# A change to a kernel

A Trainium2 kernel in raw Bass. Each change is traced through the code before it is run; then its result is given, and at the end why.

## The inputs

From the reference program:

~~~python
kernel_name = 'mk_recurrent_d1_jaxref_r4_6bab86'
~~~

The reference program's inputs, by name, type and shape:

~~~text
L0_attn_x: float32 [2, 2048, 256]
L0_attn_in_proj_w: float32 [1024, 256]
L0_attn_conv_w: float32 [512, 4]
L0_attn_conv_b: float32 [512]
L0_attn_x_proj_w: float32 [48, 512]
L0_attn_dt_proj_w: float32 [512, 16]
L0_attn_dt_proj_b: float32 [512]
L0_attn_A_log: float32 [512, 16]
L0_attn_D: float32 [512]
L0_attn_out_proj_w: float32 [256, 512]
L0_attn_mlp_w1: float32 [1024, 256]
L0_attn_mlp_w2: float32 [256, 1024]
L0_ffn_gate_w: float32 [256, 8]
L0_ffn_gate_b: float32 [8]
L0_ffn_w1: float32 [8, 256, 1024]
L0_ffn_b1: float32 [8, 1024]
L0_ffn_w2: float32 [8, 1024, 256]
L0_ffn_b2: float32 [8, 256]
~~~

## The kernel

This version passes the check below. Parts that the changes do not touch are left out, as marked.

~~~python
from contextlib import ExitStack
import concourse.bass as bass
from concourse import mybir
F32 = mybir.dt.float32
I32 = mybir.dt.int32
ALU = mybir.AluOpType
ACT = mybir.ActivationFunctionType
AX_X = mybir.AxisListType.X
P = 128
BATCH, SEQ, DM = 2, 2048, 256
DI = 2 * DM
NS = 16
RK = 16
XD = RK + 2 * NS
TAPS = 4
NE, HID = 8, 1024
BT = 512
NB = BATCH * SEQ // BT
NT = BT // P
AT = NB * NT
KC = DM // P
DC = DI // P
HC = HID // P
SLOTS = 256
TILES = (2 * BATCH * SEQ + NE * (SLOTS - 1)) // SLOTS
ZTILES = TILES + 1
LN_EPS = 1e-5
RMS_EPS = 1.1920929e-07
P_CONVW = 0
P_CONVB = P_CONVW + DC * TAPS
P_DTB = P_CONVB + DC
P_D = P_DTB + DC
P_ALOG = P_D + DC
P_GATE = P_ALOG + NS * DC
P_XPROJ = P_GATE + KC * NE
P_END = P_XPROJ + DC * XD
W1_COLS = KC * HID + HC
A_USES = ["TR0", "TR1", "IN0", "IN1", "IN2", "IN3", "XD0", "XD1", "DT0", "DT1", "DT2", "DT3"]
C_USES = (["Z%d" % c for c in range(DC)] + ["OUT0", "OUT1", "T10", "T11"]
          + [w % q for q in range(2) for w in ("M1%d0", "M1%d1", "M1%d2", "M1%d3", "M2%d0", "M2%d1")])
M_USES = ["UP0", "UP1", "UP2", "UP3", "MT", "DN0", "DN1"]
PRE_AC = NB * KC
PRE_M = 4
PER_BODY = 6
FIRST_BODY = 1
assert PER_BODY * (NB - 1 - FIRST_BODY) < TILES <= PER_BODY * (NB - FIRST_BODY)
assert PRE_AC % 2 == 0 and len(A_USES) % 2 == 0 and len(C_USES) % 2 == 0 and PER_BODY * len(M_USES) % 2 == 0
A_WORK = (["LOADX", "XR", "TR0", "TR1", "HALO", "IN0", "IN1", "IN2", "CV0", "IN3", "SL0", "CV1", "SL1", "CV2",
           "SL2", "CV3", "SL3", "HKEEP", "XD0", "XD1", "BOUT", "DT0", "DT1", "DT2", "DT3", "SP", "DT", "DTU"])
C_WORK = (["LOADN"] + ["Z%d" % c for c in range(DC)]
          + ["OUT0", "OUT1", "RMS", "NORM", "T10", "T11"]
          + [w % q for q in range(2) for w in ("M1%d0", "M1%d1", "M1%d2", "M1%d3", "M2%d0", "M2%d1")] + ["STORE"])
M_WORK = ["UP0", "UP1", "UP2", "UP3", "MT", "DN0", "DN1", "NEXT"]
COST = {"UP": 4, "MT": 1, "DN": 8, "TR": 1, "IN": 4, "XD": 4, "DT": 2, "Z": 4, "OU": 8, "T1": 1,
        "M1": 4, "M2": 8}
def cost(name):
    if name in ("DT", "DTU"):
        return 0
    return COST.get(name[:2], COST.get(name[:1], 0))
def spread(work, first, last, wait):
    total = sum(cost(w) + wait for w in work)
    slots, before = {}, 0
    for w in work:
        slots.setdefault(first + int(before * (last - first) / total), []).append(w)
        before += cost(w) + wait
    return slots
def fill(work, n, others, limit):
    work = list(work)
    total = sum(cost(w) for w, t in work) + sum(others)
    slots, done = {}, 0
    for i in range(n):
        done += others[i]
        slots[i] = []
        while work and (i == n - 1 or (done + cost(work[0][0]) / 2 < total * (i + 1) / n
                                       and sum(cost(w) > 0 for w, t in slots[i]) < limit)):
            done += cost(work[0][0])
            slots[i].append(work.pop(0))
    return slots
C_END, C_WAIT = 42, 3
A_START, A_END, A_WAIT = 38, 63, 3
LIMIT = 2
OWN_DBU = (3,)
OWN_HC = (3,)
LATER = {"act": {"M": 1, "C": 1, "A": 1}, "dve": {"Y": 3, "M": 1, "C": 1, "A": 1}, "pool": {"Y": 2}}
def schedule(with_c, with_a, tiles, later):
    n = NS * DC
    work = {"C": spread(C_WORK, 5, C_END, C_WAIT) if with_c else {}, "A": spread(A_WORK, A_START, A_END, A_WAIT) if with_a else {}}
    work["M"] = fill([(w, t) for t in range(tiles) for w in M_WORK], n,
                     [sum(cost(w) for k in "CA" for w in work[k].get(i, [])) for i in range(n)], LIMIT)
    order = []
    for i in range(n + 2):
        if i < n:
            order.append(("S", "SCAN", (i // DC, i % DC)))
        for kind in ("Y", "M", "C", "A"):
            j = i - later.get(kind, 0)
            if kind == "Y" and i < n:
                order.append(("Y", "ADD", (j // DC, j % DC)))
            elif kind == "M":
                order += [("M", w, t) for w, t in work["M"].get(j, [])]
            elif kind in ("C", "A"):
                order += [(kind, w, None) for w in work[kind].get(j, [])]
        if i % DC == DC - 1 and i < n:
            order.append(("S", "KEEP", (i // DC, None)))
    return order
def mamba_moe(nc, x, params, weights, w_dt, moe1, moe2, moe_b2, gate_b, mlp, out, bc_rows, xn_rows, s_rows,
              slot_x, slot_y):
    with ExitStack() as ctx:
        def sb(name, shape, dtype=F32):
            return ctx.enter_context(nc.sbuf_tensor(name, shape, dtype))
        def sem(name):
            return ctx.enter_context(nc.semaphore(name))
# ... lines 112 to 132 left out
        xa = sb("xa", [P, NT, DM])
        x1 = sb("x1", [P, NT, DM])
        xrT = sb("xrT", [P, 2, KC, BT])
        xpad = sb("xpad", [P, DC, TAPS - 1 + BT])
        x1T = xpad[:, 0:KC, 0:BT]
        xc = sb("xc", [P, 2, DC, BT])
        dt = sb("dt", [P, 2, DC, BT])
        dtu = sb("dtu", [P, 2, DC, BT])
        xdT = sb("xdT", [XD, BT])
# ... lines 142 to 147 left out
        dbu = sb("dbu", [P, DC, BT])
# ... lines 149 to 156 left out
        croot = sb("croot", [P, NT])
        slots = sb("slots", [P, 2, AT], I32)
# ... lines 159 to 166 left out
        AE = AT * NE
# ... lines 168 to 171 left out
        EARLY, GATEB, RED, CNT, COUNTS, NTILE, ENDS, BASE, STEPS, TI, EF = 0, 64, 72, 104, 112, 240, 248, 256, 264, 280, 328
# ... lines 173 to 183 left out
        zeros = dtu[:, :, :, :].rearrange("p b c t -> p (b c t)")[:, 0:2048]
        gy = dt[:, :, :, :].rearrange("p b c t -> p (b c t)").rearrange("p (b k t d) -> p b k t d", b=2, k=2, t=NT)
        sx = dtu[:, :, :, :].rearrange("p b c t -> p (b c t)").rearrange("p (b k t d) -> p b k t d", b=2, k=2, t=NT)
        decay = ctx.enter_context(nc.psum_tensor("decay", [P, DC, BT], F32))
        ac = ctx.enter_context(nc.psum_tensor("ac", [P, 2, 512], F32))
        mo = ctx.enter_context(nc.psum_tensor("mo", [P, 2, 512], F32))
        params_in = sem("params_in")
        wm_in = sem("wm_in")
        consts = sem("consts")
        aside = sem("aside")
        ac_full = [sem("ac_full0"), sem("ac_full1")]
        ac_free = [sem("ac_free0"), sem("ac_free1")]
        mo_full = [sem("mo_full0"), sem("mo_full1")]
        mo_free = [sem("mo_free0"), sem("mo_free1")]
# ... lines 198 to 217 left out
        softplus = sem("softplus")
# ... lines 219 to 228 left out
        scanned = sem("scanned")
# ... lines 230 to 254 left out
        s_t = s_rows.rearrange("(m p t) d -> m p (t d)", p=P, t=NT)
        slot_x_t = slot_x.rearrange("(i p r) d -> i p (r d)", p=P, r=2)
        slot_y_t = slot_y.rearrange("(i p r) d -> i p (r d)", p=P, r=2)
        def flat3(ap):
            return ap.rearrange("p t d -> p (t d)")
        def before_a(m):
            if isinstance(m, int) and m == 0:
                return PRE_AC // 2
            return m * ((len(A_USES) + len(C_USES)) // 2) + (PRE_AC - len(C_USES)) // 2
        def before_c(m):
            last = isinstance(m, int) and m == NB - 1
            a_uses = NB * len(A_USES) // 2 if last else (m + 2) * (len(A_USES) // 2)
            return a_uses + m * (len(C_USES) // 2) + PRE_AC // 2
        def before_m(n):
            return (n - FIRST_BODY) * (PER_BODY * len(M_USES) // 2) + PRE_M // 2
        def wait_formed(eng, own, sems, m, s, chunks):
            for sem_, made in ((sems[0], [c for c in range(DC) if c not in own]), (sems[1], list(own))):
                wanted = [i for i, c in enumerate(made) if c in chunks]
                if wanted:
                    if len(chunks) > 1 and sem_ is sems[1]:
                        apart(eng)
                    eng.wait_ge(sem_, m * (NS * len(made)) + (s * len(made) + wanted[-1] + 1))
        def wait_dbu(eng, m, s, chunks):
            wait_formed(eng, OWN_DBU, (dbu_ready, own_dbu_ready), m, s, chunks)
        def wait_hc(eng, m, s, chunks):
            wait_formed(eng, OWN_HC, (hc_ready, own_hc_ready), m, s, chunks)
        def full(eng, sems, before, u):
            eng.wait_ge(sems[u % 2], before + (u // 2 + 1))
        def free(eng, sems, before, u):
            eng.wait_ge(sems[u % 2], before + (u // 2 + 1))
        def read_out(eng, sems, before, u):
            eng.wait_ge(sems[u % 2], before + (u // 2 + 2))
        def apart(eng):
            eng.sem_inc(aside, 1)
        def walk(eng, do, later={}):
            def body(n, p, with_c, with_a, tiles):
                for kind, name, i in schedule(with_c, with_a, tiles, later):
                    if kind == "S":
                        do(kind, name, i, n, p)
                    elif kind == "Y" and i[0] >= 0:
                        do(kind, name, i, n, p)
                    elif kind == "Y" and with_c:
                        do(kind, name, (NS + i[0], i[1]), n - 1, 1 - p)
                    elif kind == "C":
                        do(kind, name, i, n - 1, 1 - p)
                    elif kind == "A":
                        do(kind, name, i, n + 1, 1 - p)
                    elif kind == "M":
                        do(kind, name, i, n, p)
            for name in A_WORK:
                do("A", name, None, 0, 0)
            body(0, 0, False, True, 0)
            do("M", "START", None, 0, 0)
            with eng.Fori(0, (NB - 2) // 2) as i:
                body(i * 2 + 1, 1, True, True, PER_BODY)
                body(i * 2 + 2, 0, True, True, PER_BODY)
            body(NB - 1, 1, True, False, TILES - PER_BODY * (NB - 1 - FIRST_BODY))
            for k in range(NS * DC - later.get("Y", 0), NS * DC):
                do("Y", "ADD", (k // DC, k % DC), NB - 1, 1)
            for name in C_WORK:
                do("C", name, None, NB - 1, 1)
        CONSTS = 14
        STATS = 2 * NB + 5
        AE = AT * NE
        neg_a = par[:, P_ALOG:P_ALOG + NS * DC]
        def x_dst(g):
            return xn_all[:, g * NT:(g + 1) * NT, :]
        def is_last_tile(m, i):
            return int(isinstance(m, int) and (m - FIRST_BODY) * PER_BODY + i == TILES - 1)
        def store(sp, g):
            sp.wait_ge(d_ready, g + 1)
            sp.dma_start(out_t[g // 2, g % 2], sx[:, g % 2, 0]).then_inc(stored[g % 2], 16)
        def finish(dve, g):
            b = g % 2
            dve.wait_ge(d_gate, g + 1)
            dve.wait_ge(sx_in[b], 32 * (g // 2 + 1))
            nc.vector.tensor_tensor(sx[:, b, 0], sx[:, b, 0], gy[:, b, 0], ALU.mult).then_inc(d_prod, 1)
            dve.wait_ge(d_prod, g + 1)
            nc.vector.tensor_tensor(sx[:, b, 0], sx[:, b, 0], sx[:, b, 1], ALU.add).then_inc(d_ready, 1)
        block = ctx.enter_context(nc.Block())
        @block.sync
        def _(sp):
# ... lines 337 to 353 left out
            def load_first(i):
                apart(sp)
                e = sp.value_load(eid[0:1, bass.ds(i, 1)], min_val=0, max_val=NE - 1)
                sp.dma_start(w1[:, :], moe1[bass.ds(e, 1)].rearrange("a p n -> p (a n)")).then_inc(w1_in, 16)
            def load_second(i):
                apart(sp)
                e = sp.value_load(eid[0:1, bass.ds(i, 1)], min_val=0, max_val=NE - 1)
                sp.dma_start(w2[:, :, :].rearrange("p k n -> p (k n)"),
                             moe2[bass.ds(e, 1)].rearrange("a p n -> p (a n)")).then_inc(w2_in, 16)
                sp.dma_start(b2row[:, :], moe_b2[bass.ds(e, 1)]).then_inc(w2_in, 16)
            def load_rows(i, slot):
                sp.dma_start(xs[:, slot, :, :].rearrange("p r d -> p (r d)"),
                             slot_x_t[bass.ds(i, 1)].rearrange("a p n -> p (a n)")).then_inc(xs_in[slot], 16)
            def load_b(m, s):
                sp.dma_start(bb[:, s % 2, :], bc_rows[bass.ds(m * (2 * NS) + s, 1), :].rearrange("a t -> (a t)")
                             .partition_broadcast(P)).then_inc(bb_in[s % 2], 16)
            def load_c(m, s):
                if s >= 2 or not (isinstance(m, int) and m == 0):
                    wait_hc(sp, m, s - 2, range(DC))
                    apart(sp)
                sp.dma_start(cb[:, s % 2, :], bc_rows[bass.ds(m * (2 * NS) + (NS + s), 1), :].rearrange("a t -> (a t)")
                             .partition_broadcast(P)).then_inc(cb_in[s % 2], 16)
            def do(kind, name, i, m, p):
# ... lines 377 to 393 left out
                        apart(sp)
                        load_b(m, s + 1)
                elif kind == "A" and name == "LOADX":
                    if isinstance(m, int) and m == 1:
                        full(sp, ac_full, before_a(0), A_USES.index("TR1"))
                    elif not isinstance(m, int):
                        full(sp, ac_full, before_c(m - 2), C_USES.index("T11"))
                    sp.dma_start(flat3(xa[:, :, :]), xn_t[bass.ds(m, 1)].rearrange("a p n -> p (a n)")).then_inc(xa_in, 16)
                elif kind == "C" and name == "LOADN":
                    sp.wait_ge(s_out, m * 16 + 16)
                    if isinstance(m, int) is False or m == 0:
                        sp.wait_ge(routed, 2)
                    sp.dma_start(flat3(x1[:, :, :]), xn_t[bass.ds(m, 1)].rearrange("a p n -> p (a n)")).then_inc(x1_in, 16)
                elif kind == "C" and name == "STORE":
                    read_out(sp, ac_free, before_c(m), C_USES.index("M210"))
                    read_out(sp, ac_free, before_c(m), C_USES.index("M211"))
                    sp.dma_start(s_t[bass.ds(m, 1)].rearrange("a p n -> p (a n)"), flat3(x1[:, :, :])).then_inc(s_out, 16)
                elif kind == "M":
                    if name == "START":
# ... lines 413 to 447 left out
            def iota(dst, pattern, cm=0):
                nc.gpsimd.iota(dst, pattern, base=0, channel_multiplier=cm,
                               allow_small_or_imprecise_dtypes=True).then_inc(consts, 1)
# ... lines 451 to 469 left out
            def scatter(j):
                for k in range(2):
                    pool.indirect_dma_start(
                        out=slot_x, out_offset=bass.IndirectOffsetOnAxis(ap=slots[:, k, j:j + 1], axis=0),
                        in_=xn_all[:, j, :], in_offset=None).then_inc(scattered, 16)
# ... lines 475 to 518 left out
        def _(act):
            act.wait_ge(params_in, 64)
            nc.scalar.activation(neg_a, neg_a, ACT.Exp).then_inc(neg_a_ready, 1)
            act.wait_ge(neg_a_ready, 1)
            nc.scalar.mul(neg_a, neg_a, -1.0).then_inc(neg_a_ready, 1)
            act.wait_ge(stats, STATS)
            nc.scalar.activation(roots[:, :, :], roots[:, :, :], ACT.Sqrt).then_inc(ln_root, 1)
            for g in range(NB):
                for k in range(KC):
                    u = g * KC + k
                    full(act, ac_full, 0, u)
                    nc.scalar.copy(xrT[:, g % 2, k, :], ac[:, u % 2, :]).then_inc(ac_free[u % 2], 1)
            act.wait_ge(router, 3)
            nc.scalar.activation(lg, lg, ACT.Exp).then_inc(router_exp, 1)
            def do(kind, name, i, m, p):
                if kind == "S" and name == "SCAN":
                    s, c = i
                    if s == 0 and c == 0:
                        act.wait_ge(dt_ready, m + 1)
                        act.wait_ge(neg_a_ready, 2)
                    act.wait_ge(scanned, m * (NS * DC) + (s * DC + c + 1))
                    nc.scalar.activation(decay[:, c, :], dt[:, p, c, :], ACT.Exp,
                                         scale=par[:, P_ALOG + s * DC + c:P_ALOG + s * DC + c + 1]).then_inc(decay_ready, 1)
                elif kind == "A":
                    b = before_a(m)
                    if name[:2] == "TR":
                        k = int(name[2])
                        u = A_USES.index(name)
                        full(act, ac_full, b, u)
                        nc.scalar.copy(xrT[:, p, k, :], ac[:, u % 2, :]).then_inc(ac_free[u % 2], 1)
                    elif name[:2] == "IN":
                        c = int(name[2])
                        u = A_USES.index(name)
                        full(act, ac_full, b, u)
                        nc.scalar.copy(xpad[:, c, TAPS - 1:], ac[:, u % 2, :]).then_inc(ac_free[u % 2], 1)
                    elif name[:2] == "CV":
                        c = int(name[2])
                        act.wait_ge(conv, m * (DC * TAPS) + (c + 1) * TAPS)
                        nc.scalar.activation(dtu[:, p, c, :], xc[:, p, c, :], ACT.Tanh).then_inc(tanh_c, 1)
                    elif name[:2] == "XD":
                        q = int(name[2])
                        u = A_USES.index(name)
                        if q == 0 and not (isinstance(m, int) and m == 0):
                            act.wait_ge(b_out, m * 16)
                        full(act, ac_full, b, u)
                        nc.scalar.copy(xdT[:, q * 256:q * 256 + 256], ac[0:XD, u % 2, 0:256]).then_inc(ac_free[u % 2], 1)
                    elif name == "BOUT":
                        read_out(act, ac_free, b, A_USES.index("XD0"))
                        read_out(act, ac_free, b, A_USES.index("XD1"))
                        act.dma_start(bc_rows[bass.ds(m * (2 * NS), 2 * NS), :], xdT[RK:XD, :]).then_inc(b_out, 16)
                    elif name[:2] == "DT" and len(name) == 3 and name[2] != "U":
                        c = int(name[2])
                        u = A_USES.index(name)
                        full(act, ac_full, b, u)
                        bias = par[:, P_DTB + c:P_DTB + c + 1]
                        nc.scalar.activation(dt[:, p, c, :], ac[:, u % 2, :], ACT.Abs, bias=bias).then_inc(softplus, 1)
                        nc.scalar.activation(dtu[:, p, c, :], ac[:, u % 2, :], ACT.Relu,
                                             bias=bias).then_inc(ac_free[u % 2], 1)
                    elif name == "SP":
                        act.wait_ge(softplus, m * (DC + 1) + DC)
                        nc.scalar.activation(dt[:, p, :, :], dt[:, p, :, :], ACT.Exp, scale=-1.0).then_inc(softplus, 1)
                        act.wait_ge(softplus, m * (DC + 1) + (DC + 1))
                        nc.scalar.activation(dt[:, p, :, :], dt[:, p, :, :], ACT.Ln, bias=1.0).then_inc(ln_done, 1)
                elif kind == "C":
                    b = before_c(m)
                    if name[0] == "Z":
                        u = C_USES.index(name)
                        full(act, ac_full, b, u)
                        nc.scalar.activation(th[:, u % 2, :], ac[:, u % 2, :], ACT.Tanh, scale=0.5).then_inc(z_tanh, 1)
                    elif name == "RMS":
                        act.wait_ge(rms, m * 6 + 6)
                        nc.scalar.activation(croot[:, :], croot[:, :], ACT.Sqrt).then_inc(c_root, 1)
                    elif name[:2] == "T1":
                        u = C_USES.index(name)
                        full(act, ac_full, b, u)
                        nc.scalar.copy(x1T[:, int(name[2]), :], ac[:, u % 2, :]).then_inc(ac_free[u % 2], 1)
                    elif name[:2] == "M1":
                        u = C_USES.index(name)
                        full(act, ac_full, b, u)
                        nc.scalar.activation(th[:, u % 2, :], ac[:, u % 2, :], ACT.Tanh, scale=0.5).then_inc(m_tanh, 1)
                elif kind == "M":
                    if name == "START":
                        for r in range(2):
                            full(act, mo_full, 0, 2 + r)
                            nc.scalar.copy(xsT[:, :, r:SLOTS:2], mo[:, r, 0:KC * P].rearrange("p (k t) -> p k t", k=KC)
                                           ).then_inc(mo_free[r], 1)
                        return
                    b = before_m(m)
                    if name[:2] == "UP":
# ... lines 608 to 610 left out
                        for j in range(2):
                            hc = 2 * pair + j
                            last = nc.scalar.activation(hid[:, 0, hc, :], mo[:, u % 2, j * SLOTS:(j + 1) * SLOTS],
                                                        ACT.Relu, bias=w1[:, KC * HID + hc:KC * HID + hc + 1])
                        last.then_inc(mo_free[u % 2], 1)
                    elif name == "MT":
                        u = i * len(M_USES) + M_USES.index(name)
# ... lines 618 to 620 left out
                        nc.scalar.copy(xsT[:, :, :].rearrange("p k (t r) -> p k r t", r=2),
                                       mo[:, u % 2, :].rearrange("p (k r t) -> p k r t", k=KC, r=2)).then_inc(mo_free[u % 2], 1)
                    elif name[:2] == "DN":
                        r = int(name[2])
# ... lines 625 to 644 left out
        def _(pe):
            pe.wait_ge(params_in, 64)
            pe.wait_ge(consts, CONSTS)
            for g in range(NB):
                pe.wait_ge(xn_ready, g * NT + NT)
                for k in range(KC):
                    u = g * KC + k
                    free(pe, ac_free, 0, u)
                    for j in range(NT):
                        last = pe.transpose(ac[:, u % 2, j * P:j * P + P], xn_all[:, g * NT + j, k * P:k * P + P], ident[:, :])
                    last.then_inc(ac_full[u % 2], 1)
                for k in range(KC):
                    read_out(pe, ac_free, 0, g * KC + k)
# ... lines 658 to 665 left out
            pe.matmul(mo[:, 1, AE:2 * AE], ones[:, :], sel, start=True, stop=True).then_inc(mo_full[1], 1)
            def products(dst, lhs, rhs, n):
                for k in range(n):
                    last = pe.matmul(dst, lhs(k), rhs(k), start=(k == 0), stop=(k == n - 1))
                return last
            def transposes(dst, pieces):
                for j, src in enumerate(pieces):
                    last = pe.transpose(dst[:, j * P:j * P + P], src, ident[:, :])
                return last
            def do(kind, name, i, m, p):
                if kind == "A" and name in A_USES:
                    u = A_USES.index(name)
                    b = before_a(m)
                    dst = ac[:, u % 2, :]
                    if name[:2] == "TR":
                        k = int(name[2])
                        if k == 0:
                            pe.wait_ge(xr_ready, m + 1)
                        free(pe, ac_free, b, u)
                        last = transposes(dst, [xa[:, j, k * P:k * P + P] for j in range(NT)])
                    elif name[:2] == "IN":
                        c = int(name[2])
                        if c == 0:
                            read_out(pe, ac_free, b, A_USES.index("TR0"))
                            read_out(pe, ac_free, b, A_USES.index("TR1"))
                        free(pe, ac_free, b, u)
                        last = products(dst, lambda k: w_in[:, k, c * P:c * P + P], lambda k: xrT[:, p, k, :], KC)
                    elif name[:2] == "XD":
                        q = int(name[2])
                        if q == 0:
                            pe.wait_ge(xc_ready, m * DC + DC)
                        free(pe, ac_free, b, u)
                        last = products(dst[0:XD, 0:256], lambda c: par[:, P_XPROJ + c * XD:P_XPROJ + c * XD + XD],
                                        lambda c: xc[:, p, c, q * 256:q * 256 + 256], DC)
                    else:
                        c = int(name[2])
                        if c == 0:
                            read_out(pe, ac_free, b, A_USES.index("XD0"))
                            read_out(pe, ac_free, b, A_USES.index("XD1"))
                        free(pe, ac_free, b, u)
                        last = pe.matmul(dst, wdt[:, c * P:c * P + P], xdT[0:RK, :], start=True, stop=True)
                    last.then_inc(ac_full[u % 2], 1)
                elif kind == "C" and name in C_USES:
                    u = C_USES.index(name)
                    b = before_c(m)
# ... lines 711 to 724 left out
                    elif name[:2] == "T1":
                        k = int(name[2])
                        if k == 0:
                            pe.wait_ge(x1r_ready, m + 1)
                        free(pe, ac_free, b, u)
                        last = transposes(dst, [xa[:, j, k * P:k * P + P] for j in range(NT)])
                    elif name[:2] == "M1":
                        q, pair = int(name[2]), int(name[3])
                        if q == 0 and pair == 0:
# ... lines 734 to 737 left out
                        for r in range(2):
                            hc = 2 * pair + r
                            last = products(dst[:, r * 256:r * 256 + 256], lambda k: wm1[:, k, hc * P:hc * P + P],
                                            lambda k: x1T[:, k, q * 256:q * 256 + 256], KC)
                    else:
                        q, r = int(name[2]), int(name[3])
                        if r == 0:
# ... lines 745 to 747 left out
                        last = products(dst[:, 0:DM], lambda k: hid[:, 1, k, r * P:r * P + P], lambda k: wm2[:, k, :], HC)
                    last.then_inc(ac_full[u % 2], 1)
                elif kind == "M":
                    if name == "START":
# ... lines 752 to 798 left out
            walk(pe, do)
        @block.vector
        def _(dve):
            for s_, v in ((ac_free[0], 1), (ac_free[1], 1), (mo_free[0], 1), (mo_free[1], 1), (scanned, DC),
                          (y_added, 2), (s_out, 16), (ys_out[0], 16), (ys_out[1], 16)):
                dve.sem_inc(s_, v)
            dve.wait_ge(params_in, 64)
            dve.wait_ge(consts, CONSTS)
            nc.vector.tensor_scalar(par[:, P_CONVW:P_DTB], par[:, P_CONVW:P_DTB], 0.5, None, ALU.mult).then_inc(halved, 1)
            for g in range(NB):
                dve.wait_ge(x_in[g], 16)
# ... lines 810 to 817 left out
            dve.wait_ge(stats, n)
            nc.vector.tensor_scalar(ms[:, :], mv[:, :, 1], LN_EPS, None, ALU.add).then_inc(stats, 1)
            dve.wait_ge(stats, n + 1)
            nc.vector.reciprocal(roots[:, 0, :], ms[:, :]).then_inc(stats, 1)
            dve.wait_ge(stats, n + 2)
            nc.vector.tensor_tensor(ms[:, :], mv[:, :, 1], roots[:, 0, :], ALU.mult).then_inc(stats, 1)
            dve.wait_ge(stats, n + 3)
            nc.vector.tensor_scalar(ms[:, :], ms[:, :], RMS_EPS, None, ALU.add).then_inc(stats, 1)
            dve.wait_ge(stats, n + 4)
            nc.vector.reciprocal(roots[:, 1, :], ms[:, :]).then_inc(stats, 1)
# ... lines 828 to 832 left out
            def step(ins):
                done[0] += 1
                ins.then_inc(router, 1)
                dve.wait_ge(router, done[0])
            def by_te(a):
                return a.rearrange("p (t e) -> p t e", e=NE)
            def over_e(a, n=AT):
                return a.rearrange("p (t a) -> p t a", a=1).broadcast_to([P, n, NE])
            def over_t(a, n=AT):
                return a.rearrange("p (a e) -> p a e", a=1).broadcast_to([P, n, NE])
# ... lines 843 to 901 left out
            def do(kind, name, i, m, p):
                if kind == "S" and name == "SCAN":
# ... lines 904 to 909 left out
                        apart(dve)
                    dve.wait_ge(decay_ready, m * (NS * DC) + (s * DC + c + 1))
                    wait_dbu(dve, m, s, (c,))
                    nc.vector.tensor_tensor_scan(h[:, s % 2, c, :], decay[:, c, :], dbu[:, c, :],
                                                 carry[:, p, s * DC + c:s * DC + c + 1], ALU.mult, ALU.add
                                                 ).then_inc(scanned, 1)
                    if c + 1 in OWN_DBU:
                        if s == 0 and c + 1 == OWN_DBU[0]:
                            dve.wait_ge(dtu_ready, m + 1)
                            apart(dve)
                        if c + 1 == OWN_DBU[0]:
                            dve.wait_ge(bb_in[s % 2], m * (NS * 8) + (s // 2 * 16 + 16))
                            apart(dve)
                        dve.wait_ge(scanned, m * (NS * DC) + (s * DC + c + 2))
                        nc.vector.tensor_tensor(dbu[:, c + 1, :], dtu[:, p, c + 1, :], bb[:, s % 2, :],
                                                ALU.mult).then_inc(own_dbu_ready, 1)
                elif kind == "S":
                    s = i[0]
                    dve.wait_ge(scanned, m * (NS * DC) + (s * DC + DC + DC))
                    nc.vector.tensor_copy(carry[:, p, s * DC:s * DC + DC], h[:, s % 2, :, BT - 1]).then_inc(carried, 1)
                elif kind == "Y":
                    s, c = i
# ... lines 932 to 939 left out
                    if c + 1 in OWN_HC:
                        if c + 1 == OWN_HC[0]:
                            dve.wait_ge(cb_in[s % 2], m * (NS * 8) + (s // 2 * 16 + 16))
                            apart(dve)
                        dve.wait_ge(scanned, m * (NS * DC) + (s * DC + c + 2 + DC))
                        apart(dve)
                        dve.wait_ge(y_added, m * (NS * DC) + (s * DC + c + 2))
                        nc.vector.tensor_tensor(hxc[:, (c + 1) % 2, :], h[:, s % 2, c + 1, :], cb[:, s % 2, :],
                                                ALU.mult).then_inc(own_hc_ready, 1)
                elif kind == "A":
# ... lines 950 to 956 left out
                    elif name == "HALO":
                        if not isinstance(m, int) or m >= 2:
                            dve.wait_ge(halo_kept, m)
                        nc.vector.tensor_copy(xpad[:, :, 0:TAPS - 1], halo[:, p, :, :]).then_inc(halo_in, 1)
                    elif name[:2] == "CV":
                        c = int(name[2])
                        read_out(dve, ac_free, b, A_USES.index("IN%d" % c))
                        if c == 0:
                            dve.wait_ge(halo_in, m + 1)
                            dve.wait_ge(halved, 1)
                        w = [par[:, P_CONVW + c * TAPS + k:P_CONVW + c * TAPS + k + 1] for k in range(TAPS)]
                        nc.vector.tensor_scalar(xc[:, p, c, :], xpad[:, c, 0:BT], w[0], par[:, P_CONVB + c:P_CONVB + c + 1],
                                                ALU.mult, ALU.add).then_inc(conv, 1)
                        for k in range(1, TAPS):
                            dve.wait_ge(conv, m * (DC * TAPS) + (c * TAPS + k))
                            nc.vector.scalar_tensor_tensor(out=xc[:, p, c, :], in0=xpad[:, c, k:k + BT], scalar=w[k],
                                                           in1=xc[:, p, c, :], op0=ALU.mult, op1=ALU.add).then_inc(conv, 1)
# ... lines 974 to 978 left out
                    elif name == "HKEEP":
                        nc.vector.tensor_copy(halo[:, p, :, :], xpad[:, :, BT:BT + TAPS - 1]).then_inc(halo_kept, 1)
                    elif name == "DT":
                        dve.wait_ge(ln_done, m + 1)
                        nc.vector.tensor_tensor(dt[:, p, :, :], dt[:, p, :, :], dtu[:, p, :, :], ALU.add).then_inc(dt_ready, 1)
                    elif name == "DTU":
                        dve.wait_ge(dt_ready, m + 1)
                        nc.vector.tensor_tensor(dtu[:, p, :, :], dt[:, p, :, :], xc[:, p, :, :], ALU.mult).then_inc(dtu_ready, 1)
                elif kind == "C":
                    b = before_c(m)
                    if name[0] == "Z":
# ... lines 990 to 992 left out
                        nc.vector.scalar_tensor_tensor(out=th[:, u % 2, :], in0=th[:, u % 2, :], scalar=1.0,
                                                       in1=ac[:, u % 2, :], op0=ALU.add, op1=ALU.mult).then_inc(z_silu, 1)
                        dve.wait_ge(z_silu, m * DC + (c + 1))
                        dve.wait_ge(y_added, m * (NS * DC) + ((NS - 1) * DC + c + 1 + 2))
# ... lines 997 to 1008 left out
                    elif name == "RMS":
# ... lines 1010 to 1023 left out
                        dve.wait_ge(rms, m * 6 + 4)
                        nc.vector.tensor_scalar(cms[:, :], cms[:, :], RMS_EPS, None, ALU.add).then_inc(rms, 1)
                        dve.wait_ge(rms, m * 6 + 5)
                        nc.vector.reciprocal(croot[:, :], cms[:, :]).then_inc(rms, 1)
                    elif name == "NORM":
                        dve.wait_ge(c_root, m + 1)
                        for t in range(NT):
                            last = nc.vector.tensor_scalar(xa[:, t, :], x1[:, t, :], croot[:, t:t + 1], None, ALU.mult)
                        last.then_inc(x1r_ready, 1)
                    elif name[:2] == "M1":
                        q, pair = int(name[2]), int(name[3])
# ... lines 1035 to 1038 left out
                        nc.vector.scalar_tensor_tensor(
                            out=hid[:, 1, 2 * pair:2 * pair + 2, :].rearrange("p r t -> p (r t)"), in0=th[:, u % 2, :],
                            scalar=1.0, in1=ac[:, u % 2, :], op0=ALU.add, op1=ALU.mult).then_inc(ac_free[u % 2], 1)
                    elif name[:2] == "M2":
                        q, r = int(name[2]), int(name[3])
# ... lines 1044 to 1061 left out
def kernel(**inputs):
# ... lines 1063 to 1065 left out
    def a(name):
        return np.asarray(inputs[name])
    def rows(m):
        k = m.shape[0] // P
        return m.reshape(k, P, -1).transpose(1, 0, 2).reshape(P, -1)
# ... lines 1071 to 1087 left out
    args = [nc.dram_tensor(k, v.shape, F32, kind="ExternalInput").ap() for k, v in arrays.items()]
    out = nc.dram_tensor("out", (BATCH * SEQ, DM), F32, kind="ExternalOutput").ap()
    def scratch(name, shape):
        return nc.dram_tensor(name, shape, F32, kind="Internal").ap()
# ... lines 1092 to 1097 left out
~~~

## The check

Each version is built for the chip and then run in the instruction-level simulator with its race detector on. The run must end, and the outputs must be finite and agree with the reference within bounds. A version can fail by a data race, a semaphore race, a deadlock, NaN or inf, wrong values, a read of memory that it has not written, or a refusal by the build. The simulator fills memory that was never written with NaN and refuses most reads of bytes that still belong to an earlier tile. The race detector takes semaphore waits and drains, with what follows from them, as order. Queue order serves between TensorE's matmuls and transposes, except in the row-tile case below; on another engine it does not order a compute instruction's write after an earlier compute instruction's read, whatever the distance. It also counts as data races, when nothing orders them, two engines on one PSUM bank and 32-partition quadrant, reads included; two matmuls from different row tiles of one tiling mode into one bank and quadrant; and two Pool instructions in which different Q7 cores both read or both write the same 16 partitions, the cores being counted from each operand's start partition. A wait on an engine's compute instruction covers its earlier compute instructions. Most reads of SBUF or PSUM bytes last written under another tensor's name are refused, padding included.

## Change 1, to the kernel above

~~~diff
--- before.py
+++ after.py
@@ -39,14 +39,15 @@
 C_USES = (["Z%d" % c for c in range(DC)] + ["OUT0", "OUT1", "T10", "T11"]
           + [w % q for q in range(2) for w in ("M1%d0", "M1%d1", "M1%d2", "M1%d3", "M2%d0", "M2%d1")])
 M_USES = ["UP0", "UP1", "UP2", "UP3", "MT", "DN0", "DN1"]
-PRE_AC = NB * KC
+PRE_C = NB * KC
 PRE_M = 4
 PER_BODY = 6
 FIRST_BODY = 1
 assert PER_BODY * (NB - 1 - FIRST_BODY) < TILES <= PER_BODY * (NB - FIRST_BODY)
-assert PRE_AC % 2 == 0 and len(A_USES) % 2 == 0 and len(C_USES) % 2 == 0 and PER_BODY * len(M_USES) % 2 == 0
-A_WORK = (["LOADX", "XR", "TR0", "TR1", "HALO", "IN0", "IN1", "IN2", "CV0", "IN3", "SL0", "CV1", "SL1", "CV2",
-           "SL2", "CV3", "SL3", "HKEEP", "XD0", "XD1", "BOUT", "DT0", "DT1", "DT2", "DT3", "SP", "DT", "DTU"])
+assert PRE_C % 2 == 0 and len(A_USES) % 2 == 0 and len(C_USES) % 2 == 0 and PER_BODY * len(M_USES) % 2 == 0
+A_WORK = {"LOADX": 0, "XR": 8, "TR0": 12, "TR1": 13, "HALO": 14, "IN0": 15, "IN1": 17, "IN2": 19, "IN3": 21,
+          "CV0": 24, "SL0": 28, "CV1": 29, "SL1": 33, "CV2": 34, "SL2": 38, "CV3": 39, "SL3": 43, "HKEEP": 43,
+          "XD0": 45, "XD1": 47, "BOUT": 48, "DT0": 50, "DT1": 51, "DT2": 52, "DT3": 53, "SP": 54, "DT": 57, "DTU": 59}
 C_WORK = (["LOADN"] + ["Z%d" % c for c in range(DC)]
           + ["OUT0", "OUT1", "RMS", "NORM", "T10", "T11"]
           + [w % q for q in range(2) for w in ("M1%d0", "M1%d1", "M1%d2", "M1%d3", "M2%d0", "M2%d1")] + ["STORE"])
@@ -57,13 +58,11 @@
     if name in ("DT", "DTU"):
         return 0
     return COST.get(name[:2], COST.get(name[:1], 0))
-def spread(work, first, last, wait):
-    total = sum(cost(w) + wait for w in work)
-    slots, before = {}, 0
-    for w in work:
-        slots.setdefault(first + int(before * (last - first) / total), []).append(w)
-        before += cost(w) + wait
-    return slots
+DELAY = {"LOADN": 0, "RMS": 12, "NORM": 12, "T11": 4, "OUT1": 4, "Z3": 4}
+def spread(work, first, last):
+    weight = [cost(w) + DELAY.get(w, 0) + C_WAIT for w in work]
+    return {i: [w for k, w in enumerate(work) if first + sum(weight[:k]) * (last - first) // sum(weight) == i]
+            for i in range(first, last)}
 def fill(work, n, others, limit):
     work = list(work)
     total = sum(cost(w) for w, t in work) + sum(others)
@@ -76,15 +75,15 @@
             done += cost(work[0][0])
             slots[i].append(work.pop(0))
     return slots
-C_END, C_WAIT = 42, 3
-A_START, A_END, A_WAIT = 38, 63, 3
+C_START, C_END, C_WAIT = 4, 56, 1
 LIMIT = 2
 OWN_DBU = (3,)
 OWN_HC = (3,)
 LATER = {"act": {"M": 1, "C": 1, "A": 1}, "dve": {"Y": 3, "M": 1, "C": 1, "A": 1}, "pool": {"Y": 2}}
 def schedule(with_c, with_a, tiles, later):
     n = NS * DC
-    work = {"C": spread(C_WORK, 5, C_END, C_WAIT) if with_c else {}, "A": spread(A_WORK, A_START, A_END, A_WAIT) if with_a else {}}
+    work = {"C": spread(C_WORK, C_START, C_END) if with_c else {},
+            "A": {i: [w for w in A_WORK if A_WORK[w] == i] for i in range(n)} if with_a else {}}
     work["M"] = fill([(w, t) for t in range(tiles) for w in M_WORK], n,
                      [sum(cost(w) for k in "CA" for w in work[k].get(i, [])) for i in range(n)], LIMIT)
     order = []
@@ -134,7 +133,7 @@
         x1 = sb("x1", [P, NT, DM])
         xrT = sb("xrT", [P, 2, KC, BT])
         xpad = sb("xpad", [P, DC, TAPS - 1 + BT])
-        x1T = xpad[:, 0:KC, 0:BT]
+        xb = sb("xb", [P, NT, DM])
         xc = sb("xc", [P, 2, DC, BT])
         dt = sb("dt", [P, 2, DC, BT])
         dtu = sb("dtu", [P, 2, DC, BT])
@@ -184,13 +183,16 @@
         zeros = dtu[:, :, :, :].rearrange("p b c t -> p (b c t)")[:, 0:2048]
         gy = dt[:, :, :, :].rearrange("p b c t -> p (b c t)").rearrange("p (b k t d) -> p b k t d", b=2, k=2, t=NT)
         sx = dtu[:, :, :, :].rearrange("p b c t -> p (b c t)").rearrange("p (b k t d) -> p b k t d", b=2, k=2, t=NT)
-        decay = ctx.enter_context(nc.psum_tensor("decay", [P, DC, BT], F32))
+        decay = ctx.enter_context(nc.psum_tensor("decay", [P, 2, BT], F32))
+        aa = ctx.enter_context(nc.psum_tensor("aa", [P, 2, 512], F32))
         ac = ctx.enter_context(nc.psum_tensor("ac", [P, 2, 512], F32))
         mo = ctx.enter_context(nc.psum_tensor("mo", [P, 2, 512], F32))
         params_in = sem("params_in")
         wm_in = sem("wm_in")
         consts = sem("consts")
         aside = sem("aside")
+        aa_full = [sem("aa_full0"), sem("aa_full1")]
+        aa_free = [sem("aa_free0"), sem("aa_free1")]
         ac_full = [sem("ac_full0"), sem("ac_full1")]
         ac_free = [sem("ac_free0"), sem("ac_free1")]
         mo_full = [sem("mo_full0"), sem("mo_full1")]
@@ -255,16 +257,16 @@
         s_t = s_rows.rearrange("(m p t) d -> m p (t d)", p=P, t=NT)
         slot_x_t = slot_x.rearrange("(i p r) d -> i p (r d)", p=P, r=2)
         slot_y_t = slot_y.rearrange("(i p r) d -> i p (r d)", p=P, r=2)
+        def x1T(m, p):
+            if isinstance(m, int) and m == NB - 1:
+                return xpad[:, 0:KC, 0:BT]
+            return dt[:, p, 0:KC, :]
         def flat3(ap):
             return ap.rearrange("p t d -> p (t d)")
         def before_a(m):
-            if isinstance(m, int) and m == 0:
-                return PRE_AC // 2
-            return m * ((len(A_USES) + len(C_USES)) // 2) + (PRE_AC - len(C_USES)) // 2
+            return m * (len(A_USES) // 2)
         def before_c(m):
-            last = isinstance(m, int) and m == NB - 1
-            a_uses = NB * len(A_USES) // 2 if last else (m + 2) * (len(A_USES) // 2)
-            return a_uses + m * (len(C_USES) // 2) + PRE_AC // 2
+            return m * (len(C_USES) // 2) + PRE_C // 2
         def before_m(n):
             return (n - FIRST_BODY) * (PER_BODY * len(M_USES) // 2) + PRE_M // 2
         def wait_formed(eng, own, sems, m, s, chunks):
@@ -394,10 +396,8 @@
                         apart(sp)
                         load_b(m, s + 1)
                 elif kind == "A" and name == "LOADX":
-                    if isinstance(m, int) and m == 1:
-                        full(sp, ac_full, before_a(0), A_USES.index("TR1"))
-                    elif not isinstance(m, int):
-                        full(sp, ac_full, before_c(m - 2), C_USES.index("T11"))
+                    if not (isinstance(m, int) and m == 0):
+                        full(sp, aa_full, before_a(m - 1), A_USES.index("TR1"))
                     sp.dma_start(flat3(xa[:, :, :]), xn_t[bass.ds(m, 1)].rearrange("a p n -> p (a n)")).then_inc(xa_in, 16)
                 elif kind == "C" and name == "LOADN":
                     sp.wait_ge(s_out, m * 16 + 16)
@@ -536,21 +536,23 @@
                     if s == 0 and c == 0:
                         act.wait_ge(dt_ready, m + 1)
                         act.wait_ge(neg_a_ready, 2)
-                    act.wait_ge(scanned, m * (NS * DC) + (s * DC + c + 1))
-                    nc.scalar.activation(decay[:, c, :], dt[:, p, c, :], ACT.Exp,
+                    act.wait_ge(scanned, m * (NS * DC) + (s * DC + c + 1 + 2))
+                    nc.scalar.activation(decay[:, c % 2, :], dt[:, p, c, :], ACT.Exp,
                                          scale=par[:, P_ALOG + s * DC + c:P_ALOG + s * DC + c + 1]).then_inc(decay_ready, 1)
                 elif kind == "A":
                     b = before_a(m)
                     if name[:2] == "TR":
                         k = int(name[2])
                         u = A_USES.index(name)
-                        full(act, ac_full, b, u)
-                        nc.scalar.copy(xrT[:, p, k, :], ac[:, u % 2, :]).then_inc(ac_free[u % 2], 1)
+                        if k == 0 and not (isinstance(m, int) and m < 2):
+                            full(act, ac_full, before_c(m - 2), C_USES.index("Z3"))
+                        full(act, aa_full, b, u)
+                        nc.scalar.copy(xrT[:, p, k, :], aa[:, u % 2, :]).then_inc(aa_free[u % 2], 1)
                     elif name[:2] == "IN":
                         c = int(name[2])
                         u = A_USES.index(name)
-                        full(act, ac_full, b, u)
-                        nc.scalar.copy(xpad[:, c, TAPS - 1:], ac[:, u % 2, :]).then_inc(ac_free[u % 2], 1)
+                        full(act, aa_full, b, u)
+                        nc.scalar.copy(xpad[:, c, TAPS - 1:], aa[:, u % 2, :]).then_inc(aa_free[u % 2], 1)
                     elif name[:2] == "CV":
                         c = int(name[2])
                         act.wait_ge(conv, m * (DC * TAPS) + (c + 1) * TAPS)
@@ -560,20 +562,22 @@
                         u = A_USES.index(name)
                         if q == 0 and not (isinstance(m, int) and m == 0):
                             act.wait_ge(b_out, m * 16)
-                        full(act, ac_full, b, u)
-                        nc.scalar.copy(xdT[:, q * 256:q * 256 + 256], ac[0:XD, u % 2, 0:256]).then_inc(ac_free[u % 2], 1)
+                        full(act, aa_full, b, u)
+                        nc.scalar.copy(xdT[:, q * 256:q * 256 + 256], aa[0:XD, u % 2, 0:256]).then_inc(aa_free[u % 2], 1)
                     elif name == "BOUT":
-                        read_out(act, ac_free, b, A_USES.index("XD0"))
-                        read_out(act, ac_free, b, A_USES.index("XD1"))
+                        read_out(act, aa_free, b, A_USES.index("XD0"))
+                        read_out(act, aa_free, b, A_USES.index("XD1"))
                         act.dma_start(bc_rows[bass.ds(m * (2 * NS), 2 * NS), :], xdT[RK:XD, :]).then_inc(b_out, 16)
                     elif name[:2] == "DT" and len(name) == 3 and name[2] != "U":
                         c = int(name[2])
                         u = A_USES.index(name)
-                        full(act, ac_full, b, u)
+                        if c == 0 and not (isinstance(m, int) and m < 2):
+                            full(act, ac_full, before_c(m - 2), C_USES.index("M113"))
+                        full(act, aa_full, b, u)
                         bias = par[:, P_DTB + c:P_DTB + c + 1]
-                        nc.scalar.activation(dt[:, p, c, :], ac[:, u % 2, :], ACT.Abs, bias=bias).then_inc(softplus, 1)
-                        nc.scalar.activation(dtu[:, p, c, :], ac[:, u % 2, :], ACT.Relu,
-                                             bias=bias).then_inc(ac_free[u % 2], 1)
+                        nc.scalar.activation(dt[:, p, c, :], aa[:, u % 2, :], ACT.Abs, bias=bias).then_inc(softplus, 1)
+                        nc.scalar.activation(dtu[:, p, c, :], aa[:, u % 2, :], ACT.Relu,
+                                             bias=bias).then_inc(aa_free[u % 2], 1)
                     elif name == "SP":
                         act.wait_ge(softplus, m * (DC + 1) + DC)
                         nc.scalar.activation(dt[:, p, :, :], dt[:, p, :, :], ACT.Exp, scale=-1.0).then_inc(softplus, 1)
@@ -591,7 +595,7 @@
                     elif name[:2] == "T1":
                         u = C_USES.index(name)
                         full(act, ac_full, b, u)
-                        nc.scalar.copy(x1T[:, int(name[2]), :], ac[:, u % 2, :]).then_inc(ac_free[u % 2], 1)
+                        nc.scalar.copy(x1T(m, p)[:, int(name[2]), :], ac[:, u % 2, :]).then_inc(ac_free[u % 2], 1)
                     elif name[:2] == "M1":
                         u = C_USES.index(name)
                         full(act, ac_full, b, u)
@@ -676,35 +680,35 @@
                 if kind == "A" and name in A_USES:
                     u = A_USES.index(name)
                     b = before_a(m)
-                    dst = ac[:, u % 2, :]
+                    dst = aa[:, u % 2, :]
                     if name[:2] == "TR":
                         k = int(name[2])
                         if k == 0:
                             pe.wait_ge(xr_ready, m + 1)
-                        free(pe, ac_free, b, u)
+                        free(pe, aa_free, b, u)
                         last = transposes(dst, [xa[:, j, k * P:k * P + P] for j in range(NT)])
                     elif name[:2] == "IN":
                         c = int(name[2])
                         if c == 0:
-                            read_out(pe, ac_free, b, A_USES.index("TR0"))
-                            read_out(pe, ac_free, b, A_USES.index("TR1"))
-                        free(pe, ac_free, b, u)
+                            read_out(pe, aa_free, b, A_USES.index("TR0"))
+                            read_out(pe, aa_free, b, A_USES.index("TR1"))
+                        free(pe, aa_free, b, u)
                         last = products(dst, lambda k: w_in[:, k, c * P:c * P + P], lambda k: xrT[:, p, k, :], KC)
                     elif name[:2] == "XD":
                         q = int(name[2])
                         if q == 0:
                             pe.wait_ge(xc_ready, m * DC + DC)
-                        free(pe, ac_free, b, u)
+                        free(pe, aa_free, b, u)
                         last = products(dst[0:XD, 0:256], lambda c: par[:, P_XPROJ + c * XD:P_XPROJ + c * XD + XD],
                                         lambda c: xc[:, p, c, q * 256:q * 256 + 256], DC)
                     else:
                         c = int(name[2])
                         if c == 0:
-                            read_out(pe, ac_free, b, A_USES.index("XD0"))
-                            read_out(pe, ac_free, b, A_USES.index("XD1"))
-                        free(pe, ac_free, b, u)
+                            read_out(pe, aa_free, b, A_USES.index("XD0"))
+                            read_out(pe, aa_free, b, A_USES.index("XD1"))
+                        free(pe, aa_free, b, u)
                         last = pe.matmul(dst, wdt[:, c * P:c * P + P], xdT[0:RK, :], start=True, stop=True)
-                    last.then_inc(ac_full[u % 2], 1)
+                    last.then_inc(aa_full[u % 2], 1)
                 elif kind == "C" and name in C_USES:
                     u = C_USES.index(name)
                     b = before_c(m)
@@ -727,7 +731,7 @@
                         if k == 0:
                             pe.wait_ge(x1r_ready, m + 1)
                         free(pe, ac_free, b, u)
-                        last = transposes(dst, [xa[:, j, k * P:k * P + P] for j in range(NT)])
+                        last = transposes(dst, [xb[:, j, k * P:k * P + P] for j in range(NT)])
                     elif name[:2] == "M1":
                         q, pair = int(name[2]), int(name[3])
                         if q == 0 and pair == 0:
@@ -738,7 +742,7 @@
                         for r in range(2):
                             hc = 2 * pair + r
                             last = products(dst[:, r * 256:r * 256 + 256], lambda k: wm1[:, k, hc * P:hc * P + P],
-                                            lambda k: x1T[:, k, q * 256:q * 256 + 256], KC)
+                                            lambda k: x1T(m, p)[:, k, q * 256:q * 256 + 256], KC)
                     else:
                         q, r = int(name[2]), int(name[3])
                         if r == 0:
@@ -799,7 +803,7 @@
             walk(pe, do)
         @block.vector
         def _(dve):
-            for s_, v in ((ac_free[0], 1), (ac_free[1], 1), (mo_free[0], 1), (mo_free[1], 1), (scanned, DC),
+            for s_, v in ((aa_free[0], 1), (aa_free[1], 1), (ac_free[0], 1), (ac_free[1], 1), (mo_free[0], 1), (mo_free[1], 1), (scanned, DC),
                           (y_added, 2), (s_out, 16), (ys_out[0], 16), (ys_out[1], 16)):
                 dve.sem_inc(s_, v)
             dve.wait_ge(params_in, 64)
@@ -910,7 +914,7 @@
                         apart(dve)
                     dve.wait_ge(decay_ready, m * (NS * DC) + (s * DC + c + 1))
                     wait_dbu(dve, m, s, (c,))
-                    nc.vector.tensor_tensor_scan(h[:, s % 2, c, :], decay[:, c, :], dbu[:, c, :],
+                    nc.vector.tensor_tensor_scan(h[:, s % 2, c, :], decay[:, c % 2, :], dbu[:, c, :],
                                                  carry[:, p, s * DC + c:s * DC + c + 1], ALU.mult, ALU.add
                                                  ).then_inc(scanned, 1)
                     if c + 1 in OWN_DBU:
@@ -960,10 +964,12 @@
                         nc.vector.tensor_copy(xpad[:, :, 0:TAPS - 1], halo[:, p, :, :]).then_inc(halo_in, 1)
                     elif name[:2] == "CV":
                         c = int(name[2])
-                        read_out(dve, ac_free, b, A_USES.index("IN%d" % c))
+                        read_out(dve, aa_free, b, A_USES.index("IN%d" % c))
                         if c == 0:
                             dve.wait_ge(halo_in, m + 1)
                             dve.wait_ge(halved, 1)
+                            if not (isinstance(m, int) and m < 2):
+                                full(dve, ac_full, before_c(m - 2), C_USES.index("OUT1"))
                         w = [par[:, P_CONVW + c * TAPS + k:P_CONVW + c * TAPS + k + 1] for k in range(TAPS)]
                         nc.vector.tensor_scalar(xc[:, p, c, :], xpad[:, c, 0:BT], w[0], par[:, P_CONVB + c:P_CONVB + c + 1],
                                                 ALU.mult, ALU.add).then_inc(conv, 1)
@@ -1028,7 +1034,7 @@
                     elif name == "NORM":
                         dve.wait_ge(c_root, m + 1)
                         for t in range(NT):
-                            last = nc.vector.tensor_scalar(xa[:, t, :], x1[:, t, :], croot[:, t:t + 1], None, ALU.mult)
+                            last = nc.vector.tensor_scalar(xb[:, t, :], x1[:, t, :], croot[:, t:t + 1], None, ALU.mult)
                         last.then_inc(x1r_ready, 1)
                     elif name[:2] == "M1":
                         q, pair = int(name[2]), int(name[3])
~~~

### Trace

1. The hunks in order.
- `PRE_AC` becomes `PRE_C`. `A_WORK` becomes a dict of fixed slots. `spread` is rewritten, `DELAY` is new, C now spans slots 4 to 56, and `schedule` follows.
- `x1T` stops being an alias of xpad and becomes a function: `dt[:, p, 0:KC, :]`, or xpad for block NB-1. New SBUF tile `xb`.
- PSUM: `decay` shrinks from 4 banks to 2, and a new `aa` takes 2 banks, with semaphores `aa_full` and `aa_free`.
- `before_a` and `before_c` are recounted. LOADX waits on `aa_full`.
- ACT: the decay wait is +2 and the index is `c % 2`. TR, IN, XD and DT read aa. New waits sit at TR0 (Z3) and DT0 (M113). T1 writes `x1T(m, p)`.
- PE: A goes to aa, T1 reads xb, M1 reads `x1T(m, p)`.
- DVE: initial aa_free increments, scan index `c % 2`, CV waits on aa_free plus a new wait on OUT1, and NORM writes xb.

2. PSUM space. decay is 2 x 512 fp32 = 2 banks, aa 2, ac 2, mo 2, so 8 of 8 banks. The last dimension is 2 KiB in each, so every index is its own bank. In SBUF, xb adds 4 x 256 x 4 = 4096 bytes per partition. The total cannot be formed because many tiles are left out (kernel).

3. Semaphore counts on aa. `A_USES` has 12 names, 6 per bank. `before_a(m) = m*6`. For m=0, u=0, PE waits aa_free[0] >= 1, met by the DVE initial increment. At u=2 it needs 2, met by ACT's TR0 copy. At m=1, u=0 it needs 7: initial 1 plus six reads. ACT increments once per use: TR, IN, XD, and the Relu for DT, which covers the Abs before it. At m=7, u=11, `full` waits for 42+6 = 48, the total. These agree.

4. Counts on ac. The prologue makes 16 uses, 8 per bank. `C_USES` has 4+2+2+12 = 20, 10 per bank. `before_c(0)=8`; `free` at Z0 needs 9, which is 1 + 8 copies. `before_c(7)=78`, and M211 (u=19) reaches 88 = 8+80. No A use touches ac any more in the printed lines, and the CV and BOUT waits were moved to aa_free.

5. The decay ring. Call the global scan index k. scanned starts at 4 and equals k+5 after scan k. Decay k into bank k%2 needs scan k-2 finished, a value of k+3. The line asks `m * (NS * DC) + (s * DC + c + 1 + 2)` = k+3. At k=0 it is 3 <= 4; at k=1, 4 <= 4; at k=2, 5, so scan 0. At k=64 (m=1) it is 67 = scan 62. DC is even, so `c % 2` matches k%2 across blocks. ACT writes one bank while DVE reads the other.

6. C slots. Weights: LOADN 1, Z0 to Z2 5 each, Z3 9, OUT0 9, OUT1 13, RMS 13, NORM 13, T10 2, T11 6, eight M1 at 5, four M2 at 9, STORE 1; total 158. Starts: Z3 16*52//158 = 5, slot 9; OUT0 12; OUT1 15; RMS 19; NORM 23; T10 and T11 28; M100 30; M113 134*52//158 = 44, slot 48; M211 52; STORE 55. All work lies in range(4,56), nothing is dropped, and A's slots 0 to 59 are below 64. Iterating the dict in the prologue keeps the order of insertion.

7. Does A(m) overwrite xrT before Z of C(m-2) has read it? Both run in body m-1 with parity 1-p. TR0 is at slot 12 and Z3 at 9. The ACT write follows `full(act, ac_full, before_c(m - 2), C_USES.index("Z3"))`; a PE completion covers Z0 to Z2. For m = 0 and 1 the earlier readers are prologue matmuls, in front of TR0 in the PE queue, so `full(act, aa_full, b, u)` covers them.

8. Is xc overwritten while C(m-2) needs it? CV0 at slot 24 waits for OUT1 (slot 15), which comes after the gating on which OUT depends. The gating lines are left out (kernel). The Tanh into dtu by ACT comes after conv increments, hence after the same wait. Body 0 has no C, so skipping m < 2 is right; inside Fori, m begins at 2 and is not an int, so the wait is emitted.

9. x1T in dt. T1(C m) writes dt[:, p, 0:2]. Earlier readers are ACT's own decay reads of block m. Order does not come from the queue: the chain is decay_ready, DVE scan 63, NORM's x1r_ready, PE T10, ac_full, ACT. DVE's DT and DTU reads lie before NORM on DVE and are covered too. Readers are M100 to M113. The next writer, DT0 of A(m+2) at slot 50, waits for M113 (slot 48), index 17, bank 1. This closes every middle trip. SP's in-place Exp follows DT3 through softplus.

10. The tail. C(6) in body 7 has p=0 and uses dt[:,0]; gy[:,0] is the same 2048 floats. The gather waits are left out (kernel). If they wait for the final tiles' output, PE's last DN1 follows M113 in its queue, which orders it. C(7) uses xpad; its last readers, CV3 and HKEEP of A(7), precede NORM(7) on DVE, and T10 follows NORM.

11. xa and xb. `full(sp, aa_full, before_a(m - 1), A_USES.index("TR1"))` shows PE finished with xa before LOADX(m). The removed wait for T11 concerned C's use of xa, which now lives in xb. Could RMS use xa as scratch? Its lines are partly left out (kernel). For xb, NORM writes all of NT x DM before T10; NORM(m+1) follows DVE's M1 waits of block m, which lie after T11's read.

12. xpad between blocks. IN0(m) overwrites columns that HKEEP(m-1) read. ACT passed `act.wait_ge(dt_ready, m + 1)` at the first decay of block m-1, and DVE's DT comes after HKEEP. That is ordered. HALO touches columns 0:3 only, with the conv waits before it.

13. Deadlock? New waits point backward: TR0 (ACT slot 13) to Z3 (PE 9), CV0 (DVE 25) to OUT1 (PE 15), DT0 (ACT 51) to M113 (PE 48), LOADX to TR1 of the previous body. Does the tighter decay ring close a cycle? ACT before decay k needs scan k-2; DVE work before scan k-2 needs ACT work of C, A or M of slot k-4 or less, queued before decay k. T10 at 28 needs NORM at DVE 24; XD0 at 45 needs SL3 at DVE 44. Neither waits for a later PE item. STORE blocks SP at slot 55 until DVE slot 53's M211, whose scans need rows loaded earlier. No cycle appears.

14. Weighing. No printed line fails. The riskiest new access is T1's write into dt followed by DT0's overwrite, closed by the M113 wait. Remaining doubt is in left-out lines: RMS scratch, gather waits and SBUF total. The forecast is that the version passes.

Verdict before the run: it passes the check (chance of passing: 77 in 100).

### Result

The version passed the check.

## Why change 1 passed

A near version deadlocked:

~~~text
DeadlockException: Deadlock detected!
simulate(): machine quiescent with 29 timeline(s) still parked — deadlock:
  Core 0: ACT waits for PE, PE waits for ACT.
  The program has branches, so an instruction said to be still to come may never run.
  Core 0: ACT is stuck at I-4682 (EventSemaphore, just before kernel.py:578): ac_full1 (Sem109) is 16 and must be >= 17. PE I-6076 (Matmult, kernel.py:673) adds 1 on each pass of its loop, and PE is stuck in that loop at I-6543; 39 more instructions would add to it.
[cut]
~~~

From that version to this one:

~~~diff
--- before.py
+++ after.py
@@ -76,5 +76,5 @@
             slots[i].append(work.pop(0))
     return slots
-C_START, C_END, C_WAIT = 4, 62, 1
+C_START, C_END, C_WAIT = 4, 56, 1
 LIMIT = 2
 OWN_DBU = (3,)
~~~

The tightest place is ACT's new wait at `DT0`, `full(act, ac_full, before_c(m - 2), C_USES.index("M113"))`. It protects `dt`, which now holds `x1T`, but it makes ACT wait for a C item from inside A work.

That is safe only if PE reaches `M113` before any PE item that needs ACT to get past `DT0`. `DT2` (u=10) is such an item: it shares aa bank 0 with `DT0` (u=8), and ACT frees that bank only after `DT0`. PE meets `DT2` at slot 52.

`C_START, C_END, C_WAIT = 4, 56, 1` puts `M113` at 4 + 134*52//158 = 48, ahead of every DT. With `C_END` 62 it lands at 4 + 134*58//158 = 53, behind `DT2`. ACT then waits at `DT0` for `M113`, while PE most likely stands at `DT2` waiting for ACT.

The message fits: `ac_full1` is 16 and must reach 17. For m=2, `before_c(0)` is 8, and u=17 asks 8 + 9 = 17 on bank 1. The message names ACT and PE waiting on each other, but not PE's item. The rule comes from the code: each engine takes its items in schedule order, so the awaited item must be issued before items that depend on the waiter.

On a chip. No chip run of this version is shown, and a pass in the simulator leaves that open.

The trace in hindsight. The forecast was right. Steps 6, 9 and 13 decided it: `M113` at slot 48 against `DT0` at 50. Step 13 compared slot numbers ("DT0 (ACT 51) to M113 (PE 48)") but did not name `DT2` at 52 as the PE item that would close the cycle; the near run shows that margin.

The recounts hold: total weight 158, `before_c(7)` 78, last ac count 88, last aa count 48, decay wait k+3.

Steps 8, 10 and 11 rested partly on left-out lines (gating, gather waits, RMS scratch), and step 2 left the SBUF total open. The pass settles these for the check, with no message on how each is ordered.

To carry over. When a buffer's reuse adds a wait from one interleaved work stream to another's item, compute the slots and check that the awaited item is issued before any item on its own engine that needs the waiter to proceed.
